# A change to a kernel

A Trainium2 kernel in Tile. Each change is traced through the code before it is run; then its result is given, and at the end why.

## The inputs

The reference program's inputs, by name, type and shape:

~~~text
x: float32 [16, 128, 128]
ctx_1024: float32 [16, 128, 128]
mask_Bx1xS2_ik1: int32 [16, 1, 128]
L0_attn_q_w: float32 [128, 128]
L0_attn_k_w: float32 [128, 128]
L0_attn_v_w: float32 [128, 128]
L0_attn_w1: float32 [32, 128]
L0_attn_w2: float32 [512, 32]
L0_attn_conv_w: float32 [512, 3]
L0_attn_bt_w: float32 [32, 128]
L0_attn_bt_b: float32 [32]
L0_attn_o_w: float32 [128, 256]
L0_attn_omega: float32 [1, 1, 1, 2]
L0_attn_phi: float32 [1, 1, 1, 2]
L0_xattn_Wq: float32 [128, 128]
L0_xattn_bq: float32 [128]
L0_xattn_Wk: float32 [128, 128]
L0_xattn_bk: float32 [128]
L0_xattn_Wv: float32 [128, 128]
L0_xattn_bv: float32 [128]
L0_xattn_Wo: float32 [128, 128]
L0_xattn_bo: float32 [128]
L0_xattn_g0: float32 [128]
L0_xattn_beta0: float32 [128]
L0_ffn_gate_w: float32 [8, 128]
L0_ffn_w_up: float32 [8, 384, 128]
L0_ffn_w_down: float32 [8, 128, 192]
L0_ffn_sg_gate: float32 [192, 128]
L0_ffn_sg_up: float32 [192, 128]
L0_ffn_sg_down: float32 [128, 192]
L1_attn_key: float32 [256, 2, 128]
L1_attn_value: float32 [256, 2, 128]
L1_attn_in_proj_weight: float32 [384, 128]
L1_attn_out_weight: float32 [128, 128]
L1_xattn_W: float32 [128, 256]
L1_xattn_b: float32 [128]
L1_ffn_W1: float32 [8, 128, 512]
L1_ffn_b1: float32 [8, 512]
L1_ffn_W2: float32 [8, 512, 128]
L1_ffn_b2: float32 [8, 128]
L1_ffn_Wr: float32 [128, 8]
L1_ffn_br: float32 [8]
~~~

## The kernel

This version passes the check below. Parts that the changes do not touch are left out, as marked.

~~~python
from contextlib import ExitStack
import concourse.bass as bass
import concourse.tile as tile
from concourse import mybir
from concourse.ap import dram_disjoint_views
from concourse.masks import make_identity
from concourse._compat import with_exitstack
F32 = mybir.dt.float32
I32 = mybir.dt.int32
U32 = mybir.dt.uint32
AF = mybir.ActivationFunctionType
ALU = mybir.AluOpType
AX = mybir.AxisListType
B, T, D = 16, 128, 128
N = B * T
H, HD, R = 16, 8, 2
C = 8
NC = T // C
G = 4
NG = B // G
E = 8
F0, HALF0 = 384, 192
F1 = 512
NEG = -1e30
EPS = 1e-5
NT0, NT1 = (2 * N + E * 127) // 128, (N + E * 127) // 128
ATT_SCALE = HD ** -0.5
X_SCALE = D ** -0.5
def bc(ap, axis, n):
    ap = ap.unsqueeze(axis)
    shape = list(ap.shape)
    shape[axis] = n
    return ap.to_broadcast(shape)
@with_exitstack
def tile_decoder(ctx: ExitStack, tc: tile.TileContext, a, out):
# ... lines 36 to 47 stand in the diff
        t = t[: shape[0], :n]
        if len(shape) == 3:
            t = t.rearrange("p (a b) -> p a b", a=shape[1])
        return t
    ident = const.tile([128, 128], F32, name="ident")
    make_identity(nc, ident)
    heads = const.tile([128, H], F32, name="heads")
    P.memset(heads, 1.0)
    P.affine_select(
        out=heads, in_=heads, pattern=[[-HD, H]], compare_op=ALU.is_ge, fill=0.0,
        base=0, channel_multiplier=1,
    )
    P.affine_select(
        out=heads, in_=heads, pattern=[[HD, H]], compare_op=ALU.is_ge, fill=0.0,
        base=HD - 1, channel_multiplier=-1,
    )
    experts_i = const.tile([128, E], I32, name="experts_i")
    P.iota(experts_i, pattern=[[1, E]], base=0, channel_multiplier=0)
# ... lines 66 to 71 left out
    eps_w = const.tile([128, 1], F32, name="eps_w")
    V.memset(eps_w, 1e-6)
    def load(name, shape, eng=None, pool=None):
        t = (pool or const).tile(shape, F32, name="sb_" + name)
        (eng or nc.sync).dma_start(out=t, in_=a[name])
        return t
    def load_row(name, n, eng=None, pool=None):
        t = (pool or const).tile([128, n], F32, name="sb_" + name)
        (eng or nc.scalar).dma_start(out=t, in_=a[name].partition_broadcast(128))
        return t
    dram = ctx.enter_context(tc.tile_pool(name="rows", bufs=1, space=bass.MemoryType.DRAM))
    xs0 = dram.tile([N, D], F32, name="xs0")
    ys0 = nc.dram_tensor("ys0", (2 * N, D), F32).ap()
    xs1 = dram.tile([N, D + 4], F32, name="xs1")
    before = const.tile([128, 128], F32, name="before")
    P.memset(before, 1.0)
    P.affine_select(
        out=before, in_=before, pattern=[[1, 128]], compare_op=ALU.is_gt, fill=0.0,
        base=0, channel_multiplier=-1,
# ... lines 91 to 93 left out
    lane_i = const.tile([128, 1], I32, name="lane_i")
    P.iota(lane_i, pattern=[[0, 1]], base=0, channel_multiplier=1)
    lane = const.tile([128, 1], F32, name="lane")
    V.tensor_copy(lane, lane_i)
    place_i = const.tile([128, B], I32, name="place_i")
    P.iota(place_i, pattern=[[T, B]], base=1, channel_multiplier=1)
    place = const.tile([128, B], F32, name="place")
    V.tensor_copy(place, place_i)
    across_i = const.tile([128, 128], I32, name="across_i")
    P.iota(across_i, pattern=[[1, 128]], base=0, channel_multiplier=0)
    across = const.tile([128, 128], F32, name="across")
    V.tensor_copy(across, across_i)
    number_i = const.tile([128, NT0], I32, name="number_i")
    P.iota(number_i, pattern=[[1, NT0]], base=0, channel_multiplier=0)
    number = const.tile([128, NT0], F32, name="number")
    V.tensor_copy(number, number_i)
    def layernorm(dst, src, uid, n=G, act=False):
        st = stat.tile([128, G, 6], F32, tag="st", name=f"st_{uid}")
        mv = stat.tile([128, G, 2], F32, tag="mv", name=f"mv_{uid}")
        for g in range(n):
            V.bn_stats(st[:, g, :], src[:, g, :])
            V.bn_aggr(mv[:, g, :], st[:, g, :])
        sd = stat.tile([128, G], F32, tag="sd", name=f"sd_{uid}")
        S.activation(sd[:, :n], mv[:, :n, 1], AF.Sqrt, bias=eps_ln)
        rs = stat.tile([128, G], F32, tag="rs", name=f"rs_{uid}")
        V.reciprocal(rs[:, :n], sd[:, :n])
        if act:
            nb = stat.tile([128, G], F32, tag="nb", name=f"nb_{uid}")
            V.scalar_tensor_tensor(nb[:, :n], mv[:, :n, 0], -1.0, rs[:, :n], ALU.mult, ALU.mult)
            for g in range(n):
                S.activation(
                    dst[:, g, :], src[:, g, :], AF.Identity, bias=nb[:, g : g + 1],
                    scale=rs[:, g : g + 1],
                )
            return
        for g in range(n):
            V.tensor_scalar(
                dst[:, g, :], src[:, g, :], mv[:, g, 0:1], rs[:, g : g + 1],
                ALU.subtract, ALU.mult,
            )
    def flip(dst, src, uid, eng=None):
        ps = bank([128, G, 128], f"fl_{uid}")
# ... lines 136 to 164 stand in the diff
        for i in range(3):
            nc.gpsimd.dma_start(
# ... lines 167 to 354 stand in the diff
    xbq, xbk = (load(f"x_b{k}", [D, 1], pool=late) for k in "qk")
    xbv, xbo, xg, xbeta = (load_row(f"x_{k}", D, pool=late) for k in ("bv", "bo", "g", "beta"))
    gw = load("m_gw", [D, E], pool=late)
    sup = late.tile([D, F0], F32, name="sup")
    nc.sync.dma_start(out=sup, in_=a["m_up"][:, E, :])
    sdn = late.tile([128, 2, D], F32, name="sdn")
# ... lines 361 to 474 stand in the diff
    f2b = fw.tile([128, D], F32, name="sb_f2_b")
    P.memset(f2b, 0.0)
    nc.scalar.dma_start(out=f2b[:E], in_=a["f2_b"])
    rw = load("r_w", [D, E], nc.scalar, pool=fw)
    rb = load_row("r_b", E, pool=fw)
    ipw = load("ip_w", [D, 3 * D], nc.scalar, pool=fw)
    opw = load("op_w", [D, D], nc.scalar, pool=fw)
    cw1 = load("c1_w", [D, D], nc.scalar, pool=fw)
    cw2 = load("c2_w", [D, D], nc.scalar, pool=fw)
    cb = load_row("c_b", D, pool=fw)
    def flat(t):
        return t.rearrange("p g t -> p (g t)")
    def groups(shape, tag, pool=None, bufs=NG):
        return [
            (pool or work).tile(shape, F32, tag=tag, bufs=bufs, name=f"{tag}_{i}_{g4}")
            for i in [next(count)] for g4 in range(NG)
        ]
    count = iter(range(1000))
    def flipped(x, nm):
        xt = groups([128, G, 128], "xt")
        for g4 in range(NG):
            flip(xt[g4], x[g4], f"{nm}_{g4}")
        return xt
    with tc.tile_pool(name="xatt", bufs=2, side="right") as xp:
# ... lines 499 to 502 left out
        for g4 in range(NG):
            mi = xp.tile([128, G, T], I32, tag="mi", name=f"mi_{g4}")
            nc.scalar.dma_start(
                out=mi, in_=a["mask"][g4 * G : (g4 + 1) * G].partition_broadcast(128)
# ... lines 507 to 509 left out
            cs = slice(g4 * 512, (g4 + 1) * 512)
            ps = bank([128, 512], f"pk_{g4}")
            PE.matmul(ps, lhsT=xwk, rhs=ctxT[:, cs], start=True, stop=True)
            S.activation(flat(kt[g4]), ps, AF.Identity, bias=xbk)
# ... lines 514 to 522 left out
        for g4 in range(NG):
# ... lines 524 to 527 left out
        mx = groups([128, G], "mx", xp)
        rs = groups([128, G], "rs", xp)
        for g4 in range(NG):
# ... lines 531 to 537 left out
        for g4 in range(NG):
# ... lines 539 to 541 left out
        for g4 in range(NG):
# ... lines 543 to 545 left out
        for g4 in range(NG):
            flip(wT[g4], sc[g4], f"wt_{g4}")
        oT = groups([128, G, T], "qx", xp)
        for g4 in range(NG):
# ... lines 550 to 554 left out
        for g4 in range(NG):
# ... lines 556 to 562 left out
        for g4 in range(NG):
# ... lines 564 to 568 left out
        for g4 in range(NG):
# ... lines 570 to 573 left out
        at = pool.tile([128, B, E], F32, bufs=1, name=f"at_{uid}")
# ... lines 575 to 580 left out
    def sort(pool, hots, NT, uid, weights=None):
        K = len(hots)
        def tile_(shape, name, dt=F32):
# ... lines 584 to 597 left out
        for k, sh in enumerate((1, 2, 4, 8)):
            s_, d_ = runs[k % 2], runs[1 - k % 2]
            V.tensor_tensor(d_[:, 8:, :], s_[:, 8:, :], s_[:, 8 - sh : 8 - sh + B, :], ALU.add)
        run = runs[0]
# ... lines 602 to 609 left out
        for k, sh in enumerate((1, 2, 4)):
            s_, d_ = ends[k % 2], ends[1 - k % 2]
            V.tensor_tensor(d_[:, 4:], s_[:, 4:], s_[:, 4 - sh : 4 - sh + E], ALU.add)
        end = ends[1][:, 4:]
# ... lines 614 to 620 left out
        base = tile_([128, E], "base")
# ... lines 622 to 676 left out
    with tc.tile_pool(name="mix", bufs=2, side="right") as mp:
        for g4 in range(NG):
# ... lines 679 to 682 left out
        acc = groups([128, G, D], "acc", mp)
        ps = bank([128, B, E], "plg")
        for b in range(B):
            PE.matmul(ps[:, b, :], lhsT=x2T[b // G][:, b % G, :], rhs=gw, start=True, stop=True)
        lg = mp.tile([128, B, E], F32, bufs=1, name="lg0")
# ... lines 688 to 699 left out
        _, ej_i, got = sort(mp, (hot1, hot2), NT0, "a", (p1, e2))
# ... lines 701 to 712 left out
        hid, turn = {}, iter(range(1000))
# ... lines 714 to 721 left out
        def down(key, ws, n):
            h1, h2 = hid.pop(key)
            py = bank([128, G, D], f"py_{key}")
            for k in range(n):
                ts = slice(k * 128, (k + 1) * 128)
# ... lines 727 to 729 left out
        def up_all(g4):
            pg, pu, pt = (bank([128, 512], f"p{n}_s{g4}") for n in ("g", "u", "t"))
# ... lines 732 to 760 left out
        def up(q):
# ... lines 762 to 765 left out
            xT_ = mp.tile([128, G, 128], F32, tag="xsT", name=f"xsa_{q}")
            S.copy(xT_[:, :n], ps[:, :n])
            pg, pu, pt = (bank([128, 512], f"p{m}_{q}") for m in ("g", "u", "t"))
# ... lines 769 to 788 left out
        for g4 in range(NG + 1):
# ... lines 790 to 807 left out
        x3 = groups([128, G, D], "xa", act)
        for g4 in range(NG):
# ... lines 810 to 817 left out
    with tc.tile_pool(name="batt", bufs=2, side="right") as bp:
# ... lines 819 to 823 left out
        ps = bank([128, 2, 128], "prep")
# ... lines 825 to 830 left out
        for g4 in range(NG):
# ... lines 832 to 852 left out
                pr = bp.tile([128, 8, B, B], F32, tag="pr", bufs=4, name=f"bpr_{k}_{j}")
# ... lines 854 to 858 left out
        def sums(k):
            ps = scs[k] = bank([128, 512], f"psc_{k}")
            for v in range(2):
                for c in range(4):
                    u = 2 * c + v
                    pr = prs[k, u // 4]
                    PE.matmul(
                        ps[32 * c : 32 * (c + 1), :],
                        lhsT=summed[:, v].rearrange("p a h -> p (a h)"),
                        rhs=pr[:, (u % 4) * 2 : (u % 4) * 2 + 2].rearrange("p t s u -> p (t s u)"),
                        start=(v == 0), stop=(v == 1),
                    )
            del prs[k, 0], prs[k, 1]
# ... lines 872 to 904 left out
        def project(k):
            pv = pvs.pop(k)
            ps = bank([128, 2, D], f"pob_{k}")
            for j in range(2):
                for u in range(B // 2):
                    PE.matmul(
                        ps[:, j, :],
                        lhsT=pv[:, u, j * 8 : (j + 1) * 8, :].rearrange("p t s -> p (t s)"),
                        rhs=opw, start=(u == 0), stop=False,
                    )
                t0 = k * PB + j * 8
                PE.matmul(
                    ps[:, j, :], lhsT=x3p[:, t0 : t0 + 8, :].rearrange("p t s -> p (t s)"),
                    rhs=ident, start=False, stop=True,
                )
            V.tensor_copy(x4[k // 2][:, (k % 2) * 2 : (k % 2) * 2 + 2, :], ps)
# ... lines 921 to 926 left out
        for g4 in range(NG):
            layernorm(x4[g4], x4[g4], f"x4_{g4}", act=True)
    with tc.tile_pool(name="last", bufs=2, side="right") as lp:
# ... lines 930 to 936 left out
        x5 = groups([128, G, D], "xa", act)
        for g4 in range(NG):
# ... lines 939 to 946 left out
        for g4 in range(NG):
            P.memset(x5w[g4][:, :, D:], 0.0)
        for g4 in range(NG):
            layernorm(x5[g4], yc[g4], f"x5_{g4}")
        x5T = flipped(x5, "x5")
        ps = bank([128, B, E], "plr")
        for b in range(B):
            PE.matmul(ps[:, b, :], lhsT=x5T[b // G][:, b % G, :], rhs=rw, start=True, stop=True)
        lg = lp.tile([128, B, E], F32, bufs=1, name="lg1")
# ... lines 956 to 963 left out
        for g4 in range(NG):
# ... lines 965 to 995 left out
            w1s[j] = lp.tile([128, F1], F32, tag="w1", bufs=6, name=f"w1_{j}")
# ... lines 997 to 1038 left out
                accs[q] = lp.tile([128, G, D], F32, tag="acc", name=f"acc_{q}")
# ... lines 1040 to 1095 left out
    sh = np.concatenate([f("L0_ffn_sg_gate"), f("L0_ffn_sg_up")], 0)[None]
    up = np.concatenate([f("L0_ffn_w_up"), sh], 0)
    up = np.concatenate([up[:, :128], up[:, 192:320], up[:, 128:192], up[:, 320:]], 1)
# ... lines 1099 to 1126 left out
~~~

## The check

Each version is built for the chip and then run in the instruction-level simulator with its race detector on. The run must end, and the outputs must be finite and agree with the reference within bounds. A version can fail by a data race, a semaphore race, a deadlock, NaN or inf, wrong values, a read of memory that it has not written, or a refusal by the build. The simulator fills memory that was never written with NaN and refuses most reads of bytes that still belong to an earlier tile. Tile gives a tile its slot at its first write; tiles of one tag take their slots in the order in which the code first writes them, while other ready work may be reordered; a deadlock over slots is found when the kernel is built. The race detector takes semaphore waits and drains, with what follows from them, as order. Queue order serves between TensorE's matmuls and transposes, except in the row-tile case below; on another engine it does not order a compute instruction's write after an earlier compute instruction's read, whatever the distance. It also counts as data races, when nothing orders them, two engines on one PSUM bank and 32-partition quadrant, reads included; two matmuls from different row tiles of one tiling mode into one bank and quadrant; and two Pool instructions in which different Q7 cores both read or both write the same 16 partitions, the cores being counted from each operand's start partition. A wait on an engine's compute instruction covers its earlier compute instructions. Most reads of SBUF or PSUM bytes last written under another tensor's name are refused, padding included.

## Change 1, to the kernel above

~~~diff
--- before.py
+++ after.py
@@ -36,12 +36,10 @@
     nc = tc.nc
     V, S, P, PE = nc.vector, nc.scalar, nc.gpsimd, nc.tensor
     const = ctx.enter_context(tc.tile_pool(name="const", bufs=1))
-    psum = ctx.enter_context(
-        tc.tile_pool(name="psum", bufs=8, space=bass.MemoryType.PSUM)
-    )
     stat = ctx.enter_context(tc.tile_pool(name="stat", bufs=4))
-    def bank(shape, name):
-        t = psum.tile([128, 512], F32, tag="bank", name=name)
+    psum = []
+    def bank(shape, name, tag="bank", bufs=8):
+        t = psum[-1].tile([128, 512], F32, tag=tag, bufs=bufs, name=name)
         n = 1
         for s in shape[1:]:
             n *= s
@@ -136,29 +134,45 @@
         for g in range(G):
             PE.transpose(ps[:, g, :], src[:, g, :], ident)
         (eng or S.copy)(dst, ps)
+    act = ctx.enter_context(tc.tile_pool(name="act", bufs=NG))
+    x1 = [act.tile([128, G, D], F32, tag="xa", name=f"x1_{g4}") for g4 in range(NG)]
     path = ExitStack()
+    psum.append(path.enter_context(tc.tile_pool(name="pps", bufs=1, space=bass.MemoryType.PSUM)))
     pw = path.enter_context(tc.tile_pool(name="path", bufs=1, side="right"))
-    xT = load("xT", [D, N], pool=pw)
+    ap = path.enter_context(tc.tile_pool(name="recur", bufs=2, side="right"))
+    CB = NC * G
+    xP = pw.tile([D, NG, 512], F32, name="xP")
     wqkb = load("wqkb", [D, 288], pool=pw)
     vw = load("vw", [D, D], nc.scalar, pool=pw)
     owT = load("owT", [D, R, D], nc.scalar, pool=pw)
-    vals = pw.tile([128, B, D], F32, name="vals")
-    for g4 in range(NG):
-        ps = bank([128, G, 128], f"psv_{g4}")
-        for g in range(G):
-            b = g4 * G + g
-            PE.matmul(ps[:, g, :], lhsT=xT[:, b * T : (b + 1) * T], rhs=vw, start=True, stop=True)
-        V.tensor_copy(vals[:, g4 * G : (g4 + 1) * G, :], ps)
-    qT, kT, pT_, dg = {}, {}, {}, {}
-    for hf in range(2):
-        for r in range(R):
-            for d_, n_ in ((qT, "qT"), (kT, "kT"), (pT_, "pT"), (dg, "dg")):
-                d_[hf, r] = pw.tile([128, 128, C], F32, name=f"{n_}_{hf}_{r}")
-    with tc.tile_pool(name="chunk", bufs=1, side="right") as cp, tc.tile_pool(
-        name="ctmp", bufs=2, side="right"
-    ) as ct:
-        btb = cp.tile([128, R * H], F32, name="btb")
-        nc.scalar.dma_start(out=btb, in_=a["bt_b"].partition_broadcast(128))
+    ws = [pw.tile([128, R, 512], F32, name=f"w_{u}") for u in range(NG)]
+    wbs = [pw.tile([128, R, 512], F32, name=f"wb_{u}") for u in range(NG)]
+    vals = [pw.tile([128, G, D], F32, name=f"vals_{u}") for u in range(NG)]
+    same = pw.tile([128, 128], F32, name="same")
+    V.tensor_copy(same.rearrange("p (h d) -> p h d", d=HD), bc(heads, 2, HD))
+    inner_i = pw.tile([128, 1], I32, name="inner_i")
+    V.tensor_scalar(inner_i, lane_i, HD - 1, None, ALU.bitwise_and)
+    inner = pw.tile([128, 1], F32, name="inner")
+    V.tensor_copy(inner, inner_i)
+    e8 = pw.tile([128, HD], F32, name="e8")
+    V.tensor_scalar(e8, number[:, :HD], inner, None, ALU.is_equal)
+    eye8 = pw.tile([128, HD, CB], F32, name="eye8")
+    V.tensor_copy(eye8, bc(e8, 2, CB))
+    after = pw.tile([128, C], F32, name="after")
+    V.tensor_scalar(after, number[:, :C], inner, NEG, ALU.is_gt, ALU.mult)
+    sel = pw.tile([128, C, H, C], F32, name="sel")
+    P.memset(sel, 0.0)
+    for i in range(C):
+        P.tensor_copy(sel[:, i, :, i], heads)
+    quarter = pw.tile([128, 4], F32, name="quarter")
+    V.tensor_reduce(quarter, heads.rearrange("p (j q) -> p q j", q=4), AX.X, ALU.add)
+    owm = pw.tile([128, R, 4, D], F32, name="owm")
+    for r in range(R):
+        P.tensor_tensor(owm[:, r], bc(owT[:, r, :], 1, 4), bc(quarter, 2, D), ALU.mult)
+    def directions(cp):
+        xT = [cp.tile([D, 512], F32, name=f"xT_{u}") for u in range(NG)]
+        for u in range(NG):
+            (nc.sync, nc.scalar)[u % 2].dma_start(out=xT[u], in_=a["xT"][:, u * 512 : (u + 1) * 512])
         w1 = load("w1T3", [D, 96], nc.scalar, pool=cp)
         w2c = load("w2T3", [96, 512], nc.scalar, pool=cp)
         cw = cp.tile([96, 512], F32, name="cw")
@@ -167,188 +181,375 @@
                 out=cw[32 * i : 32 * (i + 1), :],
                 in_=a["convT"][i, :].partition_broadcast(32),
             )
-        V.tensor_tensor(w2c, w2c, cw, ALU.mult)
+        btb = cp.tile([128, R * H], F32, name="btb")
+        nc.scalar.dma_start(out=btb, in_=a["bt_b"].partition_broadcast(128))
         om = cp.tile([128, R], F32, name="om")
         nc.scalar.dma_start(out=om, in_=a["omega"].partition_broadcast(128))
         ph = cp.tile([128, R], F32, name="ph")
         nc.scalar.dma_start(out=ph, in_=a["phi"].partition_broadcast(128))
-        pos_i = cp.tile([128, C], I32, name="pos_i")
-        P.iota(pos_i, pattern=[[1, C]], base=0, channel_multiplier=C)
-        V.tensor_scalar(pos_i, pos_i, T - 1, None, ALU.bitwise_and)
-        pos = cp.tile([128, C], F32, name="pos")
-        V.tensor_copy(pos, pos_i)
-        th = cp.tile([128, C, R], F32, name="th")
-        V.tensor_tensor(th, bc(pos, 2, R), bc(om, 1, C), ALU.mult)
-        V.tensor_tensor(th, th, bc(ph, 1, C), ALU.add)
+        V.tensor_tensor(w2c, w2c, cw, ALU.mult)
+        in4 = cp.tile([128, 4, 4, H], F32, name="in4")
+        P.memset(in4, 0.0)
+        for v in range(4):
+            P.tensor_copy(in4[:, v, v, :], heads)
+        out4 = cp.tile([64, 4, 128], F32, name="out4")
+        ps = bank([64, 4, 128], "pso4", "u", 1)
+        for v in range(4):
+            PE.transpose(ps[:, v, :], in4[:, v].rearrange("p a h -> p (a h)"), ident)
+        V.tensor_copy(out4, ps)
+        pos_i = cp.tile([128, C, NC], I32, name="pos_i")
+        P.iota(pos_i, pattern=[[1, C], [C, NC]], base=0, channel_multiplier=0)
+        pos = cp.tile([128, T], F32, name="pos")
+        V.tensor_copy(pos, pos_i.rearrange("p k c -> p (k c)"))
+        th = cp.tile([128, R, T], F32, name="th")
+        for r in range(R):
+            V.tensor_scalar(th[:, r], pos, om[:, r : r + 1], ph[:, r : r + 1], ALU.mult, ALU.add)
         trig = []
         two_pi = 6.283185307179586
         c1 = 6.28125
         c2 = 0.0019350051879882812
         c3 = two_pi - c1 - c2
-        for nm, quarter in (("cos", 0.25), ("sin", 0.0)):
-            n_ = cp.tile([128, C, R], F32, name="n_" + nm)
-            V.tensor_scalar(n_, th, 1.0 / two_pi, quarter, ALU.mult, ALU.add)
+        for nm, turn in (("cos", 0.25), ("sin", 0.0)):
+            n_ = cp.tile([128, R, T], F32, name="n_" + nm)
+            V.tensor_scalar(n_, th, 1.0 / two_pi, turn, ALU.mult, ALU.add)
             V.tensor_scalar(n_, n_, 12582912.0, None, ALU.add)
             V.tensor_scalar(n_, n_, 12582912.0, None, ALU.subtract)
-            y = cp.tile([128, C, R], F32, name="y_" + nm)
+            y = cp.tile([128, R, T], F32, name="y_" + nm)
             V.scalar_tensor_tensor(y, n_, -c1, th, ALU.mult, ALU.add)
             V.scalar_tensor_tensor(y, n_, -c2, y, ALU.mult, ALU.add)
             V.scalar_tensor_tensor(y, n_, -c3, y, ALU.mult, ALU.add)
-            if quarter:
+            if turn:
                 V.tensor_scalar(y, y, two_pi / 4, None, ALU.add)
             V.tensor_scalar(y, y, 3.141592, -3.141592, ALU.min, ALU.max)
             S.activation(y, y, AF.Sin)
             trig.append(y)
-        cos, sin = trig
-        eye8 = cp.tile([128, C, H, HD], F32, name="eye8")
-        V.memset(eye8, 0.0)
-        for d in range(HD):
-            V.memset(eye8[:, d, :, d], 1.0)
-        lr = cp.tile([96, B, T], F32, name="lr")
-        V.memset(lr[0:32, :, 0:2], 0.0)
-        V.memset(lr[32:64, :, 0:1], 0.0)
-        for g4 in range(NG):
-            ps = bank([96, G, T], f"pslr_{g4}")
-            PE.matmul(
-                ps.rearrange("p a b -> p (a b)"), lhsT=w1,
-                rhs=xT[:, g4 * 512 : (g4 + 1) * 512], start=True, stop=True,
-            )
-            for i in range(3):
-                sh = 2 - i
+        lr = cp.tile([96, NG, 512], F32, name="lr")
+        P.memset(lr[0:32, :, 0 : 64 + G], 0.0)
+        P.memset(lr[32:64, :, 0:G], 0.0)
+        def lowrank(u):
+            (V.tensor_copy if u % 2 else S.copy)(
+                xP[:, u].rearrange("p (k c b) -> p k c b", c=NC, b=G),
+                xT[u].rearrange("p (b c k) -> p k c b", c=NC, k=C),
+            )
+            ps = bank([96, 512], f"pslr_{u}", "l", 2)
+            PE.matmul(ps, lhsT=w1, rhs=xP[:, u], start=True, stop=True)
+            S.copy(lr[64:96, u], ps[64:96])
+            S.copy(lr[32:64, u, 64:], ps[32:64, :448])
+            S.copy(lr[32:64, u, G:64], ps[32:64, 448 : 512 - G])
+            S.copy(lr[0:32, u, 128:], ps[0:32, :384])
+            for k in range(2):
                 S.copy(
-                    lr[32 * i : 32 * (i + 1), g4 * G : (g4 + 1) * G, sh:T],
-                    ps[32 * i : 32 * (i + 1), :, 0 : T - sh],
-                )
-        lrf = lr.rearrange("p b t -> p (b t)")
-        for hf in range(2):
-            q = cp.tile([128, C, D], F32, tag="q", name=f"q_{hf}")
-            w = cp.tile([128, C, R, D], F32, tag="w", name=f"w_{hf}")
-            wb = cp.tile([128, C, R, D], F32, tag="wb", name=f"wb_{hf}")
-            bt = cp.tile([128, C, R * H], F32, tag="bt", name=f"bt_{hf}")
-            ss = cp.tile([128, C, R * H], F32, tag="ss", name=f"ss_{hf}")
-            sk = [cp.tile([128, C, D], F32, tag=f"sk{r}", name=f"sk_{hf}_{r}") for r in range(R)]
-            sp = [cp.tile([128, HD, H, HD], F32, tag=f"sp{r}", name=f"sp_{hf}_{r}") for r in range(R)]
-            qt = [cp.tile([128, C, D], F32, tag=f"qt{r}", name=f"qt_{hf}_{r}") for r in range(R)]
-            lg = [cp.tile([128, C, H, C], F32, tag=f"lg{r}", name=f"lg_{hf}_{r}") for r in range(R)]
-            for t in range(C):
-                cols = slice(hf * 1024 + t, (hf + 1) * 1024, C)
-                pa = bank([128, 288], f"pa_{hf}_{t}")
-                PE.matmul(pa, lhsT=xT[:, cols], rhs=wqkb, start=True, stop=True)
-                pb = bank([128, 512], f"pb_{hf}_{t}")
-                PE.matmul(pb, lhsT=lrf[:, cols], rhs=w2c, start=True, stop=True)
-                S.copy(q[:, t, :], pa[:, 0:128])
-                S.copy(sk[0][:, t, :], pa[:, 128:256])
-                V.tensor_copy(sk[1][:, t, :], pa[:, 128:256])
-                V.tensor_tensor(bt[:, t, :], pa[:, 256:288], btb, ALU.add)
-                wr = ct.tile([128, 2, R, D], F32, tag="wr", name=f"wr_{hf}_{t}")
-                S.activation(wr.rearrange("p a r d -> p (a r d)"), pb, AF.Silu)
-                P.tensor_tensor(wr[:, 0], wr[:, 0], bc(cos[:, t, :], 2, D), ALU.mult)
-                P.tensor_tensor(wr[:, 1], wr[:, 1], bc(sin[:, t, :], 2, D), ALU.mult)
-                V.tensor_tensor(w[:, t], wr[:, 0], wr[:, 1], ALU.add)
-                sq = ct.tile([128, R * D], F32, tag="sq", name=f"sq_{hf}_{t}")
-                S.activation(sq, w[:, t].rearrange("p r d -> p (r d)"), AF.Square)
-                V.tensor_reduce(
-                    ss[:, t, :], sq.rearrange("p (g d) -> p g d", d=HD), AX.X, ALU.add
-                )
-            S.activation(bt, bt, AF.Sigmoid)
-            V.tensor_scalar(bt, bt, 2.0, None, ALU.mult)
-            S.activation(ss, ss, AF.Sqrt, bias=eps_w)
-            V.reciprocal(ss, ss)
-            w_ = w.rearrange("p t r (h d) -> p (t r h) d", d=HD)
-            wb_ = wb.rearrange("p t r (h d) -> p (t r h) d", d=HD)
-            V.tensor_tensor(w_, w_, bc(ss.rearrange("p t g -> p (t g)"), 2, HD), ALU.mult)
-            P.tensor_tensor(wb_, w_, bc(bt.rearrange("p t g -> p (t g)"), 2, HD), ALU.mult)
+                    lr[0:32, u, k * 64 + G : (k + 1) * 64],
+                    ps[0:32, (6 + k) * 64 : (7 + k) * 64 - G],
+                )
+        def values_of(u):
+            ps = bank([128, G, 128], f"psv_{u}", "o", 1)
+            for g in range(G):
+                PE.matmul(
+                    ps[:, g, :], lhsT=xT[u][:, g * T : (g + 1) * T], rhs=vw, start=True, stop=True
+                )
+            S.copy(vals[u], ps)
+        def raw(u, sqs, w0s):
             for r in range(R):
-                P.memset(lg[r], NEG)
-            def heads_of(x):
-                return x.rearrange("p (h d) -> p h d", d=HD)
-            def against(t):
-                dots = []
+                sides = []
+                for side in range(2):
+                    ps = bank([128, 512], f"psw_{u}_{r}_{side}", "l", 2)
+                    c0 = (side * R + r) * D
+                    PE.matmul(ps, lhsT=w2c[:, c0 : c0 + D], rhs=lr[:, u], start=True, stop=True)
+                    sd = cp.tile([128, 512], F32, tag="side", bufs=4, name=f"sd_{u}_{r}_{side}")
+                    S.activation(sd, ps, AF.Silu)
+                    P.tensor_tensor(
+                        sd.rearrange("p (t b) -> p t b", b=G), sd.rearrange("p (t b) -> p t b", b=G),
+                        bc(trig[side][:, r], 2, G), ALU.mult,
+                    )
+                    sides.append(sd)
+                w0 = cp.tile([128, 512], F32, tag="w0", bufs=6, name=f"w0_{u}_{r}")
+                V.tensor_tensor(w0, *sides, ALU.add)
+                w0s[u, r] = w0
+        def squares(u, sqs, w0s):
+            for r in range(R):
+                sq = cp.tile([128, 512], F32, tag="sq", bufs=3, name=f"sq_{u}_{r}")
+                S.activation(sq, w0s[u, r], AF.Square)
+                sqs[u, r] = sq
+        def sums(u, sqs, sums_):
+            ps = bank([128, 4, 64], f"pss_{u}", "p", 1)
+            for k in range(4):
+                ts = slice(k * 128, (k + 1) * 128)
                 for r in range(R):
-                    uid = f"{hf}_{t}_{r}"
-                    wbt = bc(heads_of(wb[:, t, r, :]).rearrange("p h d -> p d h"), 3, HD)
-                    pr = ct.tile([128, HD, H, HD], F32, tag="pr", bufs=1, name=f"pr_{uid}")
-                    V.tensor_tensor(pr, sp[r], wbt, ALU.mult)
-                    s1 = ct.tile([128, H, HD], F32, tag="s1", name=f"s1_{uid}")
-                    V.tensor_reduce(s1, pr.rearrange("p d h e -> p h e d"), AX.X, ALU.add)
-                    pk = ct.tile([128, C, D], F32, tag="pr", bufs=1, name=f"pk_{uid}")
-                    V.tensor_tensor(pk[:, :t], sk[r][:, :t], bc(wb[:, t, r, :], 1, t), ALU.mult)
-                    s2 = ct.tile([128, C, H], F32, tag="s2", name=f"s2_{uid}")
-                    V.tensor_reduce(
-                        s2[:, :t].rearrange("p j h -> p (j h)"),
-                        pk[:, :t].rearrange("p j (h d) -> p (j h) d", d=HD), AX.X, ALU.add,
+                    PE.matmul(
+                        ps[:, k, r * H : (r + 1) * H], lhsT=sqs[u, r][:, ts], rhs=heads,
+                        start=True, stop=True,
                     )
-                    dots.append((s1, s2))
-                return dots
-            def steps(t, dots):
-                ups = []
-                for r in range(R):
-                    uid = f"{hf}_{t}_{r}"
-                    wt = heads_of(w[:, t, r, :])
-                    s1 = dots[r][0] if t else heads_of(wb[:, t, r, :])
-                    up = ct.tile([128, HD, H, HD], F32, tag="up", bufs=4, name=f"up_{uid}")
-                    P.tensor_tensor(
-                        up, bc(wt.rearrange("p h d -> p d h"), 3, HD), bc(s1, 1, HD), ALU.mult
+                PE.matmul(
+                    ps[:, k, 32:64], lhsT=xP[:, u, ts], rhs=wqkb[:, 256:288], start=True, stop=True
+                )
+            sb = cp.tile([128, 4, 64], F32, tag="sb", bufs=4, name=f"sb_{u}")
+            V.tensor_copy(sb[:, :, 0:32], ps[:, :, 0:32])
+            V.tensor_tensor(sb[:, :, 32:64], ps[:, :, 32:64], bc(btb, 1, 4), ALU.add)
+            sums_[u] = sb
+        def sigmoid(u, sums_):
+            S.activation(sums_[u][:, :, 32:64], sums_[u][:, :, 32:64], AF.Sigmoid)
+        def root(u, sums_):
+            S.activation(sums_[u][:, :, 0:32], sums_[u][:, :, 0:32], AF.Sqrt, bias=eps_w)
+        def spread(u, sums_, w0s):
+            sb = sums_[u]
+            V.reciprocal(sb[:, :, 0:32], sb[:, :, 0:32])
+            V.scalar_tensor_tensor(
+                sb[:, :, 32:64], sb[:, :, 32:64], 2.0, sb[:, :, 0:32], ALU.mult, ALU.mult
+            )
+            ps = bank([64, 4, 128], f"pst_{u}", "u", 1)
+            for k in range(4):
+                PE.matmul(ps[:, k, :], lhsT=sb[:, k, :], rhs=ident, start=True, stop=True)
+            sbT = cp.tile([64, 512], F32, tag="sbT", bufs=2, name=f"sbT_{u}")
+            S.copy(sbT, ps.rearrange("p k t -> p (k t)"))
+            for v in range(4):
+                pb = bank([128, 512], f"psb_{u}_{v}", "l", 2)
+                PE.matmul(pb, lhsT=out4[:, v, :], rhs=sbT, start=True, stop=True)
+                V.tensor_tensor((ws, wbs)[v // 2][u][:, v % 2], w0s[u, v % 2], pb, ALU.mult)
+        sqs, w0s, sums_ = {}, {}, {}
+        def steps(us):
+            out_ = []
+            for u in us:
+                out_ += [(lowrank, u), (raw, u, sqs, w0s)]
+            for u in us:
+                out_ += [(squares, u, sqs, w0s), (sums, u, sqs, sums_)]
+            out_ += [(sigmoid, u, sums_) for u in us] + [(root, u, sums_) for u in us]
+            out_ += [(spread, u, sums_, w0s) for u in us] + [(values_of, u) for u in us]
+            return out_
+        return steps
+    kTs, Xs, dgs = {}, {}, {}
+    def recursions(u):
+        X = [ap.tile([128, 2 * C, CB], F32, tag=f"X{r}", name=f"X_{u}_{r}") for r in range(R)]
+        K = [ap.tile([128, C - 1, CB], F32, tag=f"K{r}", bufs=1, name=f"K_{u}_{r}") for r in range(R)]
+        kT = [ap.tile([128, G, NC, C], F32, tag=f"kT{r}", name=f"kT_{u}_{r}") for r in range(R)]
+        dg = [ap.tile([128, C, CB], F32, tag=f"dg{r}", name=f"dg_{u}_{r}") for r in range(R)]
+        Xs[u], kTs[u], dgs[u] = X, kT, dg
+        raw = ap.tile([128, C, CB], F32, tag="raw", bufs=1, name=f"raw_{u}")
+        w = ws[u].rearrange("p r (k n) -> p r k n", n=CB)
+        wb = wbs[u].rearrange("p r (k n) -> p r k n", n=CB)
+        dots, pairs = {}, {}
+        def flat2(t):
+            return t.rearrange("p k n -> p (k n)")
+        def queries():
+            ps = bank([128, 512], f"psq_{u}", "s", 3)
+            PE.matmul(ps, lhsT=wqkb[:, 0:128], rhs=xP[:, u], start=True, stop=True)
+            for r in range(R):
+                S.mul(flat2(X[r][:, :C]), ps, ATT_SCALE)
+        def keys():
+            ps = bank([128, 512], f"psk_{u}", "s", 3)
+            PE.matmul(ps, lhsT=wqkb[:, 128:256], rhs=xP[:, u], start=True, stop=True)
+            S.copy(flat2(raw), ps)
+            for r in range(R):
+                S.copy(flat2(K[r]), ps[:, : (C - 1) * CB])
+                S.copy(kT[r][:, :, :, C - 1].rearrange("p b c -> p c b"),
+                       ps[:, (C - 1) * CB :].rearrange("p (c b) -> p c b", b=G))
+        def meet(r, j):
+            if j in (C - 1, C // 2 - 1):
+                pairs[r] = ap.tile([128, C, C // 2, CB], F32, tag="pairs", bufs=1, name=f"pr_{u}_{r}_{j}")
+            P.tensor_tensor(
+                pairs[r][:, j:C, j % 4, :], X[r][:, j:C, :], bc(raw[:, j, :], 1, C - j), ALU.mult
+            )
+            if j % 4:
+                return
+            ps = bank([128, 4, CB], f"psd_{u}_{r}_{j}", "s", 3)
+            for i in range(C - 1, j - 1, -1):
+                n = min(i - j + 1, 4)
+                PE.matmul(
+                    ps[:, :n].rearrange("p j n -> p (j n)"),
+                    lhsT=sel[:, i].rearrange("p h i -> p (h i)"),
+                    rhs=pairs[r][:, i, :n, :].rearrange("p j n -> p (j n)"),
+                    start=(i == C - 1), stop=(i == j),
+                )
+            V.tensor_tensor(dg[r][:, j : j + 4], ps, bc(after[:, j : j + 4], 2, CB), ALU.add)
+        def side(kind, r, s):
+            if kind == "q":
+                return X[r][:, s:C], X[r][:, s:C], C - s
+            if kind == "k":
+                return K[r][:, :s], K[r][:, :s], s
+            x = X[r][:, C:]
+            return (eye8 if s == C - 1 else x), x, C
+        def start(kind, r, s):
+            src, _, n = side(kind, r, s)
+            z = ap.tile([128, C, CB], F32, tag="z", bufs=4, name=f"z{kind}_{u}_{r}_{s}")
+            P.tensor_tensor(z[:, :n], src, bc(w[:, r, s, :], 1, n), ALU.mult)
+            ps = bank([128, C, CB], f"ps{kind}_{u}_{r}_{s}", "s", 3)
+            PE.matmul(flat2(ps[:, :n]), lhsT=same, rhs=flat2(z[:, :n]), start=True, stop=True)
+            dots[kind, r] = ps
+        def end(kind, r, s):
+            src, dst, n = side(kind, r, s)
+            ps = dots.pop((kind, r))
+            V.tensor_tensor(ps[:, :n], ps[:, :n], bc(wb[:, r, s, :], 1, n), ALU.mult)
+            if kind == "k" and s == C - 1:
+                V.tensor_tensor(
+                    kT[r][:, :, :, : C - 1].rearrange("p b c j -> p j c b"),
+                    src.rearrange("p j (c b) -> p j c b", b=G),
+                    ps[:, :n].rearrange("p j (c b) -> p j c b", b=G), ALU.subtract,
+                )
+            else:
+                V.tensor_tensor(dst, src, ps[:, :n], ALU.subtract)
+        todo = [(queries,), (keys,)]
+        live = []
+        for t in range(C):
+            for r in range(R):
+                for kind in "qik":
+                    s = t + 1 if kind == "k" else C - 1 - t
+                    if s == C:
+                        continue
+                    todo_ = []
+                    if len(live) == 2:
+                        todo_.append((end, *live.pop(0)))
+                    if kind == "q":
+                        todo_.append((meet, r, s))
+                    todo_.append((start, kind, r, s))
+                    live.append((kind, r, s))
+                    todo.append(todo_)
+        todo += [(end, *x) for x in live]
+        return todo
+    accT, ots, pts, lss, pls, qps = {}, {}, {}, {}, {}, {}
+    def chunks(cr):
+        def by_fours(ps, ws_, keys):
+            for g in range(G):
+                for j in range(4):
+                    js = slice(32 * j, 32 * (j + 1))
+                    PE.matmul(
+                        ps[js, g, : keys[g].shape[-1]],
+                        lhsT=ws_[js, g].rearrange("p q k -> p (q k)"),
+                        rhs=keys[g][js], start=True, stop=True,
                     )
-                    uk = None
-                    if t:
-                        uk = ct.tile([128, C, H, HD], F32, tag="up", bufs=4, name=f"uk_{uid}")
-                        P.tensor_tensor(uk[:, :t], bc(wt, 1, t), bc(dots[r][1][:, :t], 3, HD), ALU.mult)
-                    ups.append((up, uk))
-                return ups
-            def reflect(t, ups):
-                for r in range(R):
-                    up, uk = ups[r]
-                    V.tensor_tensor(sp[r], sp[r] if t else eye8, up, ALU.subtract)
-                    if t:
-                        V.tensor_tensor(
-                            sk[r][:, :t], sk[r][:, :t],
-                            uk[:, :t].rearrange("p j h d -> p j (h d)"), ALU.subtract,
-                        )
-            def ask(t):
-                prods = []
-                qh = heads_of(q[:, t, :]).rearrange("p h d -> p d h")
-                for r in range(R):
-                    uid = f"{hf}_{t}_{r}"
-                    pq = ct.tile([128, HD, H, HD], F32, tag="pq", bufs=4, name=f"pq_{uid}")
-                    P.tensor_tensor(pq, sp[r], bc(qh, 3, HD), ALU.mult)
-                    pl = ct.tile([128, C, D], F32, tag="pq", bufs=4, name=f"pl_{uid}")
-                    P.tensor_tensor(
-                        pl[:, : t + 1], sk[r][:, : t + 1], bc(q[:, t, :], 1, t + 1), ALU.mult
+        def blocks(g4, i, r):
+            if i % 4:
+                return
+            qp = qps[r] = cr.tile(
+                [128, 2, 4 * G, 4, C], F32, tag="qp", bufs=3, name=f"qp_{g4}_{i}_{r}"
+            )
+            for k in range(2):
+                src = Xs[g4][r][:, k * C : (k + 1) * C, i * G : (i + 4) * G]
+                V.tensor_tensor(
+                    qp[:, k], bc(src.rearrange("p s n -> p n s"), 2, 4),
+                    bc(bc(quarter, 1, 4 * G), 3, C), ALU.mult,
+                )
+        def scores(g4, i, r):
+            uid = f"{g4}_{r}_{i}"
+            n = C * i
+            blocks(g4, i, r)
+            kr = kTs[g4][r]
+            pl = pls[g4, i, r] = bank([128, G, T], f"psl_{uid}", "l", 2)
+            V.tensor_copy(
+                pl[:, :, n : n + C],
+                dgs[g4][r][:, :, i * G : (i + 1) * G].rearrange("p j b -> p b j"),
+            )
+            if not i:
+                return
+            keys = [kr[:, g].rearrange("p c k -> p (c k)")[:, :n] for g in range(G)]
+            cs = slice((i % 4) * G, (i % 4 + 1) * G)
+            by_fours(pl, qps[r][:, 0, cs], keys)
+            if i < NC - 1:
+                pu = bank([128, G, T], f"psu_{uid}", "u", 1)
+                by_fours(pu, qps[r][:, 1, cs], keys)
+                V.tensor_copy(kr[:, :, :i, :].rearrange("p g c k -> p g (c k)"), pu[:, :, :n])
+        def softmax(g4, i, r):
+            uid = f"{g4}_{r}_{i}"
+            m, n = C * (i + 1), 32 * (i // 4 + 1)
+            pl = pls.pop((g4, i, r))
+            ls = lss[g4, i, r] = cr.tile([128, G, T], F32, tag="ls", bufs=4, name=f"ls_{uid}")
+            mx = stat.tile([128, G], F32, tag="mx", name=f"mx_{uid}")
+            V.tensor_reduce(mx, pl[:, :, :m], AX.X, ALU.max, negate=True)
+            sm = stat.tile([128, G], F32, tag="sm", name=f"sm_{uid}")
+            for g in range(G):
+                S.activation(
+                    ls[:, g, :m], pl[:, g, :m], AF.Exp, bias=mx[:, g : g + 1],
+                    accum_out=sm[:, g : g + 1],
+                )
+            V.reciprocal(sm, sm)
+            if m < n:
+                P.memset(ls[:, :, m:n], 0.0)
+            P.tensor_tensor(ls[:, :, :m], ls[:, :, :m], bc(sm, 2, m), ALU.mult)
+        def values(g4, i, r):
+            uid = f"{g4}_{r}_{i}"
+            n = 32 * (i // 4 + 1)
+            ls = lss.pop((g4, i, r))
+            pp = bank([n, G, 128], f"psp_{uid}", "p", 1)
+            for g in range(G):
+                PE.transpose(pp[:, g, :], ls[:, g, :n], ident)
+            ks = slice((i % 4) * C, (i % 4 + 1) * C)
+            if i % 4 == 0:
+                pts[r] = cr.tile([128, G, H, 32], F32, tag="pt", name=f"pt_{uid}")
+            pt = pts[r]
+            S.copy(pt[:n, :, :, ks], pp.rearrange("p g (h k) -> p g h k", k=C))
+            if i % 4 != 3:
+                return
+            po = bank([128, G, 128], f"pso_{uid}", "o", 1)
+            for g in range(G):
+                for j in range(4):
+                    js = slice(32 * j, 32 * (j + 1))
+                    PE.matmul(
+                        po[js, g, :], lhsT=vals[g4][:n, g, js],
+                        rhs=pt[:n, g, 4 * j : 4 * (j + 1), :].rearrange("p h k -> p (h k)"),
+                        start=True, stop=True,
                     )
-                    prods.append((pq, pl))
-                return prods
-            def answer(t, prods):
-                for r in range(R):
-                    pq, pl = prods[r]
-                    V.tensor_reduce(
-                        heads_of(qt[r][:, t, :]), pq.rearrange("p d h e -> p h e d"), AX.X, ALU.add
+            ot = ots[r] = cr.tile([128, 4, G, 32], F32, tag="ot", bufs=3, name=f"ot_{uid}")
+            ev = S.copy if r else V.tensor_copy
+            ev(ot.rearrange("p q g k -> p g q k"), po.rearrange("p g (q k) -> p g q k", k=32))
+        def project(g4, i, r):
+            if i % 4 != 3 or r != R - 1:
+                return
+            py = bank([128, G, 32], f"psy_{g4}_{i}", "o", 1)
+            for r_ in range(R):
+                for q in range(4):
+                    PE.matmul(
+                        py.rearrange("p g k -> p (g k)"), lhsT=owm[:, r_, q, :],
+                        rhs=ots[r_][:, q].rearrange("p g k -> p (g k)"),
+                        start=(r_ == 0 and q == 0), stop=(r_ == R - 1 and q == 3),
                     )
-                    V.tensor_reduce(
-                        lg[r][:, : t + 1, :, t],
-                        pl[:, : t + 1].rearrange("p j (h d) -> p j h d", d=HD), AX.X, ALU.add,
-                    )
-            prods = None
-            for t in range(C):
-                dots = against(t) if t else None
-                ups = steps(t, dots)
-                if prods:
-                    answer(t - 1, prods)
-                reflect(t, ups)
-                prods = ask(t)
-            answer(C - 1, prods)
-            for r in range(R):
-                lgf = lg[r].rearrange("p j h i -> p j (h i)")
-                spf = sp[r].rearrange("p d h e -> p d (h e)")
-                for d_, src in ((qT, qt[r]), (kT, sk[r]), (pT_, spf), (dg, lgf)):
-                    for k0 in range(0, C, 4):
-                        ps = bank([128, 4, 128], f"pst_{hf}_{r}_{k0}")
-                        for k in range(4):
-                            PE.transpose(ps[:, k, :], src[:, k0 + k, :], ident)
-                        S.copy(
-                            d_[hf, r][:, :, k0 : k0 + 4].rearrange("p c k -> p k c"), ps
-                        )
-    act = ctx.enter_context(tc.tile_pool(name="act", bufs=NG))
+            if g4 not in accT:
+                accT[g4] = cr.tile([128, G, NC, C], F32, tag="accT", name=f"accT_{g4}")
+            acc = accT[g4]
+            res = xP[:, g4].rearrange("p (k c b) -> p b c k", c=NC, b=G)
+            V.tensor_tensor(
+                acc[:, :, i - 3 : i + 1], py.rearrange("p g (c k) -> p g c k", k=C),
+                res[:, :, i - 3 : i + 1], ALU.add,
+            )
+            if i == NC - 1:
+                pn = bank([128, G, D], f"psn_{g4}", "o", 1)
+                for g in range(G):
+                    PE.transpose(pn[:, g, :], acc[:, g].rearrange("p c k -> p (c k)"), ident)
+                layernorm(x1[g4], pn, f"x1_{g4}")
+        todo = [(g4, i, r) for g4 in range(NG) for i in range(NC) for r in range(R)]
+        stages = (scores, softmax, values, project)
+        out_ = []
+        for k in range(len(todo) + len(stages) - 1):
+            out_.append([
+                (fn, *todo[k - lag]) for lag, fn in enumerate(stages) if 0 <= k - lag < len(todo)
+            ])
+        return out_
+    def run(step):
+        if isinstance(step, list):
+            for x in step:
+                run(x)
+        else:
+            step[0](*step[1:])
+    def weave(one, other):
+        done = 0
+        for k, step in enumerate(one):
+            run(step)
+            upto = len(other) * (k + 1) // len(one)
+            for x in other[done:upto]:
+                run(x)
+            done = upto
+        if not one:
+            run(other)
+    with tc.tile_pool(name="chunk", bufs=1, side="right") as cp:
+        steps = directions(cp)
+        run(steps([0]))
+        weave(recursions(0), steps(range(1, NG)))
+    cr = path.enter_context(tc.tile_pool(name="cross", bufs=2, side="right"))
+    parts = chunks(cr)
+    each = NC * R
+    for u in range(NG):
+        last = u == NG - 1
+        weave(parts[u * each : None if last else (u + 1) * each], [] if last else recursions(u + 1))
+    path.close()
+    psum[:] = [ctx.enter_context(tc.tile_pool(name="psum", bufs=8, space=bass.MemoryType.PSUM))]
     late = ctx.enter_context(tc.tile_pool(name="late", bufs=1))
     ctxT = load("ctxT", [D, N], pool=late)
     xwq, xwk, xwv, xwo = (load(f"x_w{k}", [D, D], pool=late) for k in "qkvo")
@@ -361,114 +562,6 @@
     P.memset(sdn[:, 1], 0.0)
     nc.sync.dma_start(out=sdn[:, 0], in_=a["m_dn"][:, E, :])
     nc.sync.dma_start(out=sdn[64:128, 1], in_=a["m_dn2"][:, E, :])
-    x1 = [act.tile([128, G, D], F32, tag="xa", name=f"x1_{g4}") for g4 in range(NG)]
-    with tc.tile_pool(name="cross", bufs=2, side="right") as cr:
-        quarter = cr.tile([128, 4], F32, bufs=1, name="quarter")
-        V.tensor_reduce(quarter, heads.rearrange("p (j q) -> p q j", q=4), AX.X, ALU.add)
-        owm = cr.tile([128, R, 4, D], F32, bufs=1, name="owm")
-        for r in range(R):
-            V.tensor_tensor(owm[:, r], bc(owT[:, r, :], 1, 4), bc(quarter, 2, D), ALU.mult)
-        quarter_g = bc(bc(quarter, 1, G), 3, C)
-        def by_fours(ps, ws, keys):
-            for g in range(G):
-                for j in range(4):
-                    js = slice(32 * j, 32 * (j + 1))
-                    PE.matmul(
-                        ps[js, g, :], lhsT=ws[js, g].rearrange("p q k -> p (q k)"),
-                        rhs=keys[g][js], start=True, stop=True,
-                    )
-        def rows(t, g4, r):
-            gs = slice((g4 % 2) * G, (g4 % 2) * G + G)
-            return t[g4 // 2, r].rearrange("p (b c) k -> p b c k", c=NC)[:, gs]
-        accT, ots, pts, lss = {}, {}, {}, {}
-        def scores(g4, i, r):
-            uid = f"{g4}_{r}_{i}"
-            n = C * i
-            qr, kr, pr, dr = (rows(t, g4, r) for t in (qT, kT, pT_, dg))
-            ls = lss[g4, i, r] = cr.tile([128, G, T], F32, tag="ls", bufs=5, name=f"ls_{uid}")
-            P.tensor_copy(ls[:, :, n : n + C], dr[:, :, i, :])
-            if not i:
-                return
-            keys = [kr[:, g].rearrange("p c k -> p (c k)")[:, :n] for g in range(G)]
-            qb = cr.tile([128, G, 4, C], F32, tag="qb", name=f"qb_{uid}")
-            V.tensor_tensor(qb, bc(qr[:, :, i, :], 2, 4), quarter_g, ALU.mult)
-            pl = bank([128, G, n], f"psl_{uid}")
-            by_fours(pl, qb, keys)
-            S.copy(ls[:, :, :n], pl)
-            if i < NC - 1:
-                pb = cr.tile([128, G, 4, C], F32, tag="pb", name=f"pb_{uid}")
-                P.tensor_tensor(pb, bc(pr[:, :, i, :], 2, 4), quarter_g, ALU.mult)
-                pu = bank([128, G, n], f"psu_{uid}")
-                by_fours(pu, pb, keys)
-                V.tensor_copy(kr[:, :, :i, :].rearrange("p g c k -> p g (c k)"), pu)
-        def softmax(g4, i, r):
-            uid = f"{g4}_{r}_{i}"
-            m = C * (i + 1)
-            ls = lss[g4, i, r][:, :, :m]
-            mx = stat.tile([128, G], F32, tag="mx", name=f"mx_{uid}")
-            V.tensor_reduce(mx, ls, AX.X, ALU.max)
-            V.tensor_tensor(ls, ls, bc(mx, 2, m), ALU.subtract)
-            S.activation(ls, ls, AF.Exp, scale=ATT_SCALE)
-            sm = stat.tile([128, G], F32, tag="sm", name=f"sm_{uid}")
-            V.tensor_reduce(sm, ls, AX.X, ALU.add)
-            V.reciprocal(sm, sm)
-            P.tensor_tensor(ls, ls, bc(sm, 2, m), ALU.mult)
-        def values(g4, i, r):
-            uid = f"{g4}_{r}_{i}"
-            m = C * (i + 1)
-            ls = lss.pop((g4, i, r))
-            pp = bank([m, G, 128], f"psp_{uid}")
-            for g in range(G):
-                PE.transpose(pp[:, g, :], ls[:, g, :m], ident)
-            ks = slice((i % 4) * C, (i % 4 + 1) * C)
-            n = 32 * (i // 4 + 1)
-            if i % 4 == 0:
-                pts[r] = cr.tile([128, G, H, 32], F32, tag="pt", bufs=3, name=f"pt_{uid}")
-                P.memset(pts[r][n - 32 : n], 0.0)
-            pt = pts[r]
-            S.copy(pt[:m, :, :, ks], pp.rearrange("p g (h k) -> p g h k", k=C))
-            if i % 4 != 3:
-                return
-            po = bank([128, G, 128], f"pso_{uid}")
-            for g in range(G):
-                for j in range(4):
-                    js = slice(32 * j, 32 * (j + 1))
-                    PE.matmul(
-                        po[js, g, :], lhsT=vals[:n, g4 * G + g, js],
-                        rhs=pt[:n, g, 4 * j : 4 * (j + 1), :].rearrange("p h k -> p (h k)"),
-                        start=True, stop=True,
-                    )
-            ot = ots[r] = cr.tile([128, 4, G, 32], F32, tag="ot", bufs=3, name=f"ot_{uid}")
-            ev = S.copy if r else V.tensor_copy
-            ev(ot.rearrange("p q g k -> p g q k"), po.rearrange("p g (q k) -> p g q k", k=32))
-        def project(g4, i, r):
-            if i % 4 != 3 or r != R - 1:
-                return
-            py = bank([128, G, 32], f"psy_{g4}_{i}")
-            for r_ in range(R):
-                for q in range(4):
-                    PE.matmul(
-                        py.rearrange("p g k -> p (g k)"), lhsT=owm[:, r_, q, :],
-                        rhs=ots[r_][:, q].rearrange("p g k -> p (g k)"),
-                        start=(r_ == 0 and q == 0), stop=(r_ == R - 1 and q == 3),
-                    )
-            if g4 not in accT:
-                accT[g4] = cr.tile([128, G, T], F32, tag="accT", name=f"accT_{g4}")
-            acc, ts = accT[g4], slice((i - 3) * C, (i + 1) * C)
-            res = xT.rearrange("p (b t) -> p b t", t=T)[:, g4 * G : (g4 + 1) * G]
-            V.tensor_tensor(acc[:, :, ts], py, res[:, :, ts], ALU.add)
-            if i == NC - 1:
-                pn = bank([128, G, D], f"psn_{g4}")
-                for g in range(G):
-                    PE.transpose(pn[:, g, :], acc[:, g, :], ident)
-                layernorm(x1[g4], pn, f"x1_{g4}")
-        todo = [(g4, i, r) for g4 in range(NG) for i in range(NC) for r in range(R)]
-        stages = (scores, softmax, values, project)
-        for k in range(len(todo) + len(stages) - 1):
-            for lag, fn in enumerate(stages):
-                if 0 <= k - lag < len(todo):
-                    fn(*todo[k - lag])
-    path.close()
     work = ctx.enter_context(tc.tile_pool(name="work", bufs=2))
     fw = ctx.enter_context(tc.tile_pool(name="fw", bufs=1))
     f1b = load("f1_b", [128, E, F1 // 128], nc.scalar, pool=fw)
~~~

### Trace

1. Inventory, in diff order.
 - Hunk 1: the PSUM pool becomes a stack `psum`; `bank` takes a tag and a `bufs`.
 - Hunk 2, setup: `act`, `x1`, PSUM pool `pps`, pools `path` and `recur`; tiles `xP`, `ws`, `wbs`, `vals`, `same`, `eye8`, `after`, `sel`, `owm`.
 - `directions`: low-rank convolution, phases, norms, written feature-major; PSUM tags `l`, `p`, `u`, `o`.
 - `recursions`: tags `X{r}`, `K{r}`, `kT{r}`, `dg{r}`, `raw`, `pairs`, `z`; PSUM tag `s`.
 - `chunks`: `scores`, `softmax`, `values`, `project`, tags `qp`, `ls`, `pt`, `ot`, `accT`.
 - `run`/`weave` interleave the lists; then `path.close()` and the old eight-bank pool.
 - Hunk 3: the old cross section goes.

2. PSUM count. Tags in `pps`: `l` 2, `u` 1, `o` 1, `p` 1, `s` 3, giving 8 banks of 2 KiB, which is all there are. `flip` with the default tag is not called in the printed path code. The eight-bank pool opens only after `path.close()`.

3. SBUF size. `path` is about 62 KiB. `recur` is X 16384 + K 3584 + kT 8192 + dg 8192 + raw 2048 + pairs 8192 + z 8192 = 54784 bytes. `chunk` is about 64 KiB, `act` 16 KiB, and the printed constants and statistics a few KiB. That is near 200 KiB against about 208 KiB, so more than 5 KiB remains by this rough sum. `cross` (about 46 KiB) opens after `chunk` closes.

4. Time layout. `xP` index is k*64 + c*4 + b, time is 8c + k. Is the shift by one right at k = 0? `lr[32:64, u, G:64]` takes `ps[32:64, 448 : 512 - G]`, which is k = 7 of chunk c-1; columns 0:4 are memset. The shift by two covers k = 0 from 384:444 and k = 1 from 448:508, with 0:4 and 64:68 left at zero. All 512 columns are written before `rhs=lr[:, u]`.

5. Norms. `out4[v*16+h, v, p]` is `heads[p, h]`, so `pb` spreads column group v of `sb`: groups 0 and 1 are reciprocal roots, groups 2 and 3 are 2·beta times them. This equals the old `w` and `wb`. Operands suit their engines: `P.tensor_tensor` on `sd` sees only SBUF, and the Vector products have one PSUM input each.

6. Do the two partial Pool memsets on `lr` leave any bytes unordered? The two memsets cover disjoint partitions, and PE's read of `lr[:, u]` depends on both, so the later `sd` products wait through PE and ScalarE.

7. Chunk reads. `ls[:, :, m:n]` is memset, so `pp` transposes n written columns; `pt[:n]` gets its four `ks` ranges over i%4 = 0..3 before `po` reads it. `pl` is filled at n:n+8 by Vector and 0:n by PE. A `start=True` matmul clears bits, not data, as the Trainium skill's PSUM page states, so the Vector part stays.

8. Algebra of `recursions`. q rows take H_7 down to H_j+1 before `meet` with key j, the transpose of the old key updates. `eye8` reflected by w_7..w_0 gives the old state transposed, as `pT_` had it. The values agree if the schedule exists.

9. Slots in `directions`. `w0` has 6 slots: u = 0 is done at `spread(0)`, then u = 1..3 take six. `sq` 3, `sb` 4 and `side` 4 are consumed before they would wrap on something later.

10. Slots in `meet`. The line is `pairs[r] = ap.tile([128, C, C // 2, CB], F32, tag="pairs", bufs=1, ...)`, at j = 7 and j = 3, for each r. One slot serves both r. The loop is `for t in range(C): for r in range(R): for kind in "qik"`. At t = 0: `meet(0, 7)` first writes pr_0_7, then `meet(1, 7)` first writes pr_1_7. pr_0_7 is still to be written by `meet(0, 6)`, `meet(0, 5)`, `meet(0, 4)` at t = 1, 2, 3, and read by the `sel` matmuls only when j % 4 == 0, at j = 4. So pr_1_7 cannot get its slot before the t = 3 work of r = 0.

11. Can reordering save it by pulling the r = 0 meets forward? Follow what the blocked `meet(1, 7)` holds up. It reads `X[1][:, 7:8]`. `end("q", 1, 7)` writes those same bytes through `V.tensor_tensor(dst, src, ps[:, :n], ALU.subtract)`, so it must come after that read.

12. `start("q", 1, 6)` reads `X[1][:, 6:8]` into `z`, so it needs `end("q", 1, 7)`. Its matmul first writes psq_1_6 in tag `s`; its product first writes zq_1_6 in tag `z`.

13. What must r = 0 have to reach j = 4? `meet(0, 4)` reads `X[0][:, 4:8]` after `end("q", 0, 5)`, which needs psq_0_5 from `start("q", 0, 5)` at t = 2. In code order psq_1_6 (t = 1) precedes psq_0_5 (t = 2) in tag `s`, and zq_1_6 precedes zq_0_5 in tag `z`. First writes within a tag keep code order, so psq_0_5 waits for psq_1_6.

14. The ring closes: pr_1_7's first write waits for the release of pr_0_7; that release waits for `meet(0, 4)` and its matmuls; `meet(0, 4)` waits for `end("q", 0, 5)`; that waits for psq_0_5, which is behind psq_1_6; psq_1_6 waits for `end("q", 1, 7)`; and that waits for `meet(1, 7)`, the first write of pr_1_7.

15. Could another slot of `s` or `z` break the ring? No number of slots does, since the link is the order of first writes within the tag. Could `recur`'s `bufs=2` apply instead? The call gives `bufs=1` for this tag, as `raw` does.

16. The remaining places. `qp` and `ot` with 3 slots and `pt` with 2 are used in r-alternating groups, each finished before its slot is wanted again: pt for (i = 4, r = 0) comes when (i = 0, r = 0) was read at i = 3. `pls` keeps two banks between `scores` and the next trip's `softmax`. `K` and `raw` with one slot are used up inside one u.

17. Weighing. The slot ring in `pairs` is met in the first call, `recursions(0)`, and holds on every ordering that keeps the tag order; no value, race or space fault found comes before it. The forecast is that the build finds a deadlock over slots.

Verdict before the run: it deadlocks (chance of passing: 4 in 100).

### Result

The version deadlocked.

~~~text
DeadlockException: Deadlock detected!
Tile pr_0_1_7_390 (needed by I-391, InstTensorTensor from kernel.py::349) is waiting for a slot of tag 'pairs' of pool 'recur' (bufs=1); all of that tag's slots are held by pr_0_0_7_339.
If the tiles on a line above must be live at the same time, raise bufs= for their tag or give some of them another tag.
  line 1216, in kernel: with tile.TileContext(nc) as tc:
~~~

## Trying a fix

Steps 10 to 14 found this fault. The message's pr_0_1_7_390, needed by I-391, is u = 0, r = 1, j = 7; the holder pr_0_0_7_339 is r = 0 in the single slot of `pairs` (bufs=1). Here each r gets its own tag.

~~~diff
--- before.py
+++ after.py
@@ -346,5 +346,5 @@
         def meet(r, j):
             if j in (C - 1, C // 2 - 1):
-                pairs[r] = ap.tile([128, C, C // 2, CB], F32, tag="pairs", bufs=1, name=f"pr_{u}_{r}_{j}")
+                pairs[r] = ap.tile([128, C, C // 2, CB], F32, tag=f"pairs{r}", bufs=1, name=f"pr_{u}_{r}_{j}")
             P.tensor_tensor(
                 pairs[r][:, j:C, j % 4, :], X[r][:, j:C, :], bc(raw[:, j, :], 1, C - j), ALU.mult
~~~

With a tag per r, the tile for j = 3 waits only for the matmuls of its own r at j = 4, which come earlier in code order. The cost is 8192 bytes: `recur` grows to 62976. The main risk left is a race that the deadlock hid, such as the Pool memset of `lr[32:64]` beside full-width Pool work. Chance of passing: 66 in 100.

The patched version passed the check.

The passing run confirms a buildable slot order and that space, values and races satisfy the check; it was not run on a chip. The patch cures the fault: each r keeps one 8192-byte slot, so `pairs` gives up no overlap and no part of the change. The forecast's feared race at `P.memset(lr[32:64, :, 0:G], 0.0)` did not appear. Its total rests partly on left-out constants. The code shows no other place to mend.

## Why change 1 failed

The deciding rule, given with the check, is that a tile takes its slot at its first write and tiles of one tag are first written in code order. Before the change, the products that `against` reduces shared the one-slot tag `pr`: each was read by its own `V.tensor_reduce` before the next tile of the tag was written, so no tile of that tag stayed live over a later trip of the loop.

On a chip. The build stops while the instructions are being ordered, so no program exists and nothing reaches a chip.

The trace in hindsight. Step 10 decided it, naming the two tiles that the message names; steps 11 to 14 closed the ring through code that the message does not show, and step 15 ruled out the pool's `bufs=2`. Two details are false, and neither bears on the verdict. Step 1 calls the diff's fourth hunk the third. In step 8, q row i takes H_i, not H_7, down to H_j+1, since `side` gives `X[r][:, s:C]` and so reflects a row only for s up to i.

Recounted: 8 PSUM banks, `recur` 54784 bytes before the patch, the `lr` shift columns, and `cross` 12288 + 8192 + 16384 + 6144 + 4096 = 47104 bytes. The patched version, with 8192 bytes more, settles the doubts over space, values and the remaining slots for that run. The pools and constants sum to about 200 KiB before the patch, with no bearing on the verdict; step 3 rested partly on left-out lines. That more `s` or `z` slots would not help was not run.

To carry over. When a tile stays in use over several loop trips, and another tile of the same tag is first written before its last use, count the tiles live at once against that tag's `bufs`, then check whether data dependences or the tag order of other tiles stop the first from finishing early.
